# A change to a kernel

A Trainium2 kernel in Tile for eight cores. Each change is traced through the code before it is run; then its result is given, and at the end why.

## The inputs

From the reference program:

~~~python
kernel_name = 'mk_xattn_seq_d1_seqx_r4_1eb0af'
~~~

The reference program's inputs, by name, type and shape, before any split over the cores:

~~~text
x: bfloat16 [16, 128, 320]
ctx_768: bfloat16 [16, 128, 192]
L0_xattn_Wq: bfloat16 [320, 320]
L0_xattn_Wk: bfloat16 [192, 320]
L0_xattn_Wv: bfloat16 [192, 320]
L0_xattn_Wq_ca: bfloat16 [4, 320]
L0_xattn_Wk_ca: bfloat16 [192, 320]
L0_xattn_Wv_ca: bfloat16 [192, 320]
L0_xattn_Wout: bfloat16 [320, 320]
L0_xattn_b_out: bfloat16 [320]
~~~

## The kernel

This version passes the check below.

~~~python
from concourse import mybir
from concourse.ap import dram_disjoint_views
from concourse.libnrt import PhysicalAddress, get_dma_mask_from_physical
from concourse.replica_groups import logical_to_physical_core_id
BF = mybir.dt.bfloat16
F32 = mybir.dt.float32
ACT = mybir.ActivationFunctionType
ALU = mybir.AluOpType
AX = mybir.AxisListType
ENG = mybir.EngineType
SCALE = 40.0 ** -0.5
def input_shard_spec():
    eight = ("core_a", "core_b", "hbm")
    return {"x": (eight, None, None), "ctx_768": (eight, None, None)}
def route(arm, rank):
    first = arm.logical - arm.logical % 8
    dst = logical_to_physical_core_id(first, arm.node_id_4)
    src = logical_to_physical_core_id(first + rank, arm.node_id_4)
    return PhysicalAddress.from_phys(dst, node_id=arm.node_id_4), get_dma_mask_from_physical(src, dst)
def kernel(tc, ins, outs):
    nc = tc.nc
    out = outs[0]
    x, ctx = ins["x"], ins["ctx_768"]
    Wq, Wk, Wv = ins["L0_xattn_Wq"], ins["L0_xattn_Wk"], ins["L0_xattn_Wv"]
    Wqca, Wkca, Wvca = ins["L0_xattn_Wq_ca"], ins["L0_xattn_Wk_ca"], ins["L0_xattn_Wv_ca"]
    Wout, bout = ins["L0_xattn_Wout"], ins["L0_xattn_b_out"]
    mm = nc.tensor.matmul
    tr = nc.tensor.transpose
    vcopy = nc.vector.tensor_copy
    acopy = nc.scalar.copy
    with (
        tc.sbuf_pool(name="c", bufs=1) as cp,
        tc.psum_pool(name="ps", bufs=8) as pp,
        tc.manual_schedule(engines={ENG.PE, ENG.DVE, ENG.Activation, ENG.Pool}),
    ):
        def bank(dt=F32):
            return pp.tile([128, 512 if dt == F32 else 1024], dt, name="bank", tag="bank")
        every = [cp.tile([128, 8, 320], BF, name=f"every{b}") for b in range(2)]
        mine = [cp.tile([128, 320], BF, name=f"mine{b}") for b in range(2)]
        x_sb = cp.tile([128, 2, 384], BF, name="x_sb")
        ctx_sb = cp.tile([128, 2, 192], BF, name="ctx_sb")
        wq_sb = cp.tile([128, 3, 384], BF, name="wq_sb")
        wqca_sb = cp.tile([4, 384], BF, name="wqca_sb")
        wk_sb = cp.tile([96, 2, 320], BF, name="wk_sb")
        wv_sb = cp.tile([96, 2, 320], BF, name="wv_sb")
        wkca_sb = cp.tile([96, 2, 384], BF, name="wkca_sb")
        wvca_sb = cp.tile([96, 2, 384], BF, name="wvca_sb")
        wo_sb = cp.tile([128, 2, 320], BF, name="wo_sb")
        wo2 = [cp.tile([128, 320], BF, name=f"wo2{b}") for b in range(2)]
        nc.gpsimd.dma_start(out=wqca_sb[:, 0:320], in_=Wqca[:, :])
        nc.sync.dma_start(out=x_sb[:, :, 0:320], in_=x.rearrange("b s c -> s b c"))
        nc.sync.dma_start(out=wq_sb[:, 0:2, 0:320], in_=Wq[0:256, :].rearrange("(k p) n -> p k n", p=128))
        nc.sync.dma_start(out=wq_sb[0:64, 2, 0:320], in_=Wq[256:320, :])
        nc.sync.dma_start(out=ctx_sb[:], in_=ctx.rearrange("b s c -> s b c"))
        nc.sync.dma_start(out=wk_sb[:], in_=Wk.rearrange("(k p) n -> p k n", p=96))
        nc.sync.dma_start(out=wv_sb[:], in_=Wv.rearrange("(k p) n -> p k n", p=96))
        nc.sync.dma_start(out=wkca_sb[:, :, 0:320], in_=Wkca.rearrange("(k p) n -> p k n", p=96))
        nc.sync.dma_start(out=wvca_sb[:, :, 0:320], in_=Wvca.rearrange("(k p) n -> p k n", p=96))
        nc.sync.dma_start(out=wo_sb[:], in_=Wout[0:256, :].rearrange("(k p) n -> p k n", p=128))
        warm = cp.tile([128, 1], F32, name="warm")
        zeros = cp.tile([128, 512], BF, name="zeros")
        ident = cp.tile([128, 128], BF, name="ident")
        ones = cp.tile([128, 128], BF, name="ones")
        mask = cp.tile([128, 3, 8], BF, name="mask")
        rsel = cp.tile([128, 128], BF, name="rsel")
        wqg = cp.tile([128, 3, 8, 64], BF, name="wqg")
        wkp = cp.tile([96, 2, 8, 64], BF, name="wkp")
        V = [cp.tile([124, 8, 41], BF, name=f"V{b}") for b in range(2)]
        X1 = [cp.tile([128, 8, 41], BF, name=f"X1{b}") for b in range(2)]
        U = [cp.tile([128, 384], BF, name=f"U{k}") for k in range(4)]
        nc.vector.memset(warm[:], 0.0)
        nc.scalar.activation(out=warm[:], in_=warm[:], func=ACT.Exp)
        nc.vector.memset(zeros[:], 0.0)
        nc.vector.memset(x_sb[:, :, 320:384], 0.0)
        nc.vector.memset(wq_sb[:, :, 320:384], 0.0)
        nc.vector.memset(wq_sb[64:128, 2, 0:320], 0.0)
        nc.vector.memset(wqca_sb[:, 320:384], 0.0)
        nc.vector.memset(wqg[:, :, :, 40:64], 0.0)
        nc.vector.memset(wkp[:, :, :, 40:64], 0.0)
        nc.vector.memset(wkca_sb[:, :, 320:384], 0.0)
        nc.vector.memset(wvca_sb[:, :, 320:384], 0.0)
        for b in range(2):
            nc.vector.memset(wo2[b][64:128, :], 0.0)
            nc.sync.dma_start(out=wo2[b][0:64, :], in_=Wout[256:320, :])
            nc.sync.dma_start(out=wo2[b][96:97, :], in_=bout[:].unsqueeze(0))
        for b in range(2):
            nc.vector.memset(X1[b][:, :, 40:41], 1.0)
            nc.vector.memset(V[b][:, :, 40:41], 1.0)
        nc.gpsimd.memset(ones[:], 1.0)
        nc.gpsimd.memset(rsel[:], 0.0)
        nc.gpsimd.affine_select(out=ident[:], in_=ones[:], pattern=[[-1, 128]], compare_op=ALU.is_equal, fill=0.0, base=0, channel_multiplier=1)
        nc.gpsimd.affine_select(out=mask[:], in_=ones[:, 0:24].rearrange("p (a b) -> p a b", a=3), pattern=[[128, 3], [-40, 8]], compare_op=ALU.is_ge, fill=0.0, base=0, channel_multiplier=1)
        nc.gpsimd.affine_select(out=mask[:], in_=mask[:], pattern=[[-128, 3], [40, 8]], compare_op=ALU.is_ge, fill=0.0, base=39, channel_multiplier=-1)
        nc.gpsimd.affine_select(out=rsel[:], in_=rsel[:], pattern=[[-1, 128]], compare_op=ALU.not_equal, fill=1.0, base=40 - 124, channel_multiplier=1)
        nc.gpsimd.affine_select(out=rsel[:], in_=rsel[:], pattern=[[-1, 128]], compare_op=ALU.not_equal, fill=1.0, base=104 - 124, channel_multiplier=1)
        nc.gpsimd.affine_select(out=rsel[:], in_=rsel[:], pattern=[[0, 128]], compare_op=ALU.is_ge, fill=0.0, base=-124, channel_multiplier=1)
        for k in range(4):
            nc.gpsimd.memset(U[k][:, 320:384], 0.0)
        for b in range(2):
            nc.gpsimd.memset(U[2 + b][:, 352:353], 1.0)
        w = bank()
        for k in range(4):
            mm(w[:], lhsT=zeros[:, 0:128], rhs=zeros[:], start=(k == 0), stop=(k == 3))
        xT = [cp.tile([128, 3, 128], BF, name=f"xT{b}") for b in range(2)]
        step = {}
        ps0 = {}
        def x_flip(b):
            t = ps0[b] = bank(BF)
            for c in range(3):
                tr(t[:, c * 128:(c + 1) * 128], x_sb[:, b, c * 128:(c + 1) * 128], ident[:])
        def wqca_flip():
            t = ps0["wc"] = bank(BF)
            for c in range(3):
                tr(t[:, 4 * c:4 * c + 4], wqca_sb[:, c * 128:(c + 1) * 128], ident[0:4, 0:4])
        def wqca_mask():
            nc.vector.tensor_tensor(
                out=wqg[:, :, :, 40:44],
                in0=ps0["wc"][:, 0:12].rearrange("p (c t) -> p c t", c=3).unsqueeze(2).to_broadcast([128, 3, 8, 4]),
                in1=mask[:].unsqueeze(3).to_broadcast([128, 3, 8, 4]), op=ALU.mult)
        def wq_pad(c, cpy):
            cpy(out=wqg[:, c, :, 0:40], in_=wq_sb[:, c, 0:320].rearrange("p (h d) -> p h d", h=8))
        wqT = cp.tile([128, 3, 384], BF, name="wqT")
        def wq_flip(cs):
            t = bank(BF)
            for k, c in enumerate(cs):
                for n in range(3):
                    tr(t[:, (n * len(cs) + k) * 128:(n * len(cs) + k + 1) * 128], wq_sb[:, c, n * 128:(n + 1) * 128], ident[:])
            return t
        def wq_evict(t, cs, cpy):
            cpy(out=wqT[:, :, cs[0] * 128:(cs[-1] + 1) * 128], in_=t[:, 0:384 * len(cs)].rearrange("p (n c) -> p n c", n=3))
        flips = {}
        step["w01"] = lambda: flips.update({0: wq_flip((0, 1))})
        step["wcf"], step["wcm"] = wqca_flip, wqca_mask
        for b in range(2):
            step[f"xf{b}"] = lambda b=b: x_flip(b)
            step[f"xf{b}e"] = lambda cpy, b=b: cpy(out=xT[b][:].rearrange("p c s -> p (c s)"), in_=ps0[b][:, 0:384])
            step[f"x1{b}"] = lambda cpy, b=b: cpy(out=X1[b][:, :, 0:40], in_=x_sb[:, b, 0:320].rearrange("p (h d) -> p h d", h=8))
        for c in range(3):
            step[f"pad{c}"] = lambda cpy, c=c: wq_pad(c, cpy)
        for c in range(2):
            step[f"kp{c}"] = lambda cpy, c=c: cpy(out=wkp[:, c, :, 0:40], in_=wk_sb[:, c, :].rearrange("p (h d) -> p h d", h=8))
        QG = [cp.tile([128, 4, 128], BF, name=f"QG{b}") for b in range(2)]
        KT = [cp.tile([128, 4, 124], BF, name=f"KT{b}") for b in range(2)]
        cT = cp.tile([96, 2, 2, 128], BF, name="cT")
        caZ = cp.tile([128, 2, 128], BF, name="caZ")
        ca_sb = cp.tile([128, 48], BF, name="ca_sb")
        cabd = cp.tile([128, 3, 4, 8, 4], BF, name="cabd")
        M2 = cp.tile([128, 3, 2, 32], BF, name="M2")
        def qg_steps(b, h):
            ps = []
            def project():
                t = bank()
                ps.append(t)
                for p in range(2 * h, 2 * h + 2):
                    for c in range(3):
                        mm(t[:, (p % 2) * 128:(p % 2) * 128 + 128], lhsT=wqg[:, c, 2 * p:2 * p + 2, :].rearrange("p a d -> p (a d)"),
                           rhs=xT[b][:, c, :], start=(c == 0), stop=(c == 2))
            step[f"qg{b}{h}"] = project
            step[f"qg{b}{h}e"] = lambda cpy: cpy(out=QG[b][:, 2 * h:2 * h + 2, :].rearrange("p a s -> p (a s)"), in_=ps[0][:, 0:256])
        def ctx_steps():
            ps = {}
            def rows():
                t = ps["ca"] = bank()
                mm(t[:, 0:256].rearrange("p (b j e) -> p b j e", b=2, e=2), lhsT=rsel[:],
                   rhs=ctx_sb[:].rearrange("p b (j e) -> p b j e", e=3)[:, :, :, 0:2], start=True, stop=True)
                mm(t[:, 0:256].rearrange("p (b s) -> p b s", b=2)[:, :, 127], lhsT=rsel[:], rhs=ctx_sb[:, :, 191], start=True, stop=True)
            def flip():
                t = ps["cT"] = bank(BF)
                for c in range(2):
                    for b in range(2):
                        tr(t[0:96, (2 * c + b) * 128:(2 * c + b + 1) * 128], ctx_sb[:, b, c * 96:(c + 1) * 96], ident[:])
            step["ca"], step["cT"] = rows, flip
            step["cae"] = lambda cpy: cpy(out=caZ[:].rearrange("p b s -> p (b s)"), in_=ps["ca"][:, 0:256])
            step["cTe"] = lambda cpy: cpy(out=cT[:].rearrange("p c b s -> p (c b s)"), in_=ps["cT"][0:96, 0:512])
        def kv_steps(b):
            ps = {}
            def keys():
                t = ps["k"] = bank()
                for p in range(4):
                    for c in range(2):
                        mm(t[:, p * 124:(p + 1) * 124], lhsT=wkp[:, c, 2 * p:2 * p + 2, :].rearrange("p a d -> p (a d)"),
                           rhs=cT[:, c, b, 0:124], start=(c == 0), stop=(c == 1))
            def vals():
                t = ps["v"] = bank()
                for c in range(2):
                    mm(t[0:124, 0:320], lhsT=cT[:, c, b, 0:124], rhs=wv_sb[:, c, :], start=(c == 0), stop=(c == 1))
            step[f"k{b}"], step[f"v{b}"] = keys, vals
            step[f"k{b}e"] = lambda cpy: cpy(out=KT[b][:].rearrange("p a s -> p (a s)"), in_=ps["k"][:, 0:496])
            step[f"v{b}e"] = lambda cpy: cpy(out=V[b][:, :, 0:40], in_=ps["v"][0:124, 0:320].rearrange("p (h d) -> p h d", h=8))
        def weight_steps():
            ps = {}
            def ca_kv():
                t = ps["ckv"] = bank()
                for n in range(3):
                    for kv, w in ((0, wkca_sb), (1, wvca_sb)):
                        for c in range(2):
                            mm(t[:, 16 * n + 8 * kv:16 * n + 8 * kv + 8], lhsT=w[:, c, n * 128:(n + 1) * 128], rhs=cT[:, c, :, 124:128],
                               start=(c == 0), stop=(c == 1))
            def per_head():
                for n in range(3):
                    nc.gpsimd.tensor_tensor(
                        out=cabd[:, n, :, :, :],
                        in0=ca_sb[:, 16 * n:16 * n + 16].rearrange("p (g t) -> p g t", g=4).unsqueeze(2).to_broadcast([128, 4, 8, 4]),
                        in1=mask[:, n, :].unsqueeze(1).unsqueeze(3).to_broadcast([128, 4, 8, 4]), op=ALU.mult)
            def m2():
                t = ps["m2"] = bank()
                for c in range(3):
                    for n in range(3):
                        mm(t[:, c * 64:(c + 1) * 64], lhsT=wqT[:, n, c * 128:(c + 1) * 128],
                           rhs=cabd[:, n, 0:2, :, :].rearrange("p b h t -> p (b h t)"), start=(n == 0), stop=(n == 2))
            def w2():
                t = ps["w2"] = bank()
                for n in range(3):
                    mm(t[:, 0:320], lhsT=cabd[:, n, :, :, :].rearrange("p k h t -> p (k h t)"),
                       rhs=wo_sb[:, n, :] if n < 2 else wo2[0][:], start=(n == 0), stop=(n == 2))
            step["w01e"] = lambda cpy: wq_evict(flips[0], (0, 1), cpy)
            step["w2f"] = lambda: flips.update({1: wq_flip((2,))})
            step["w2fe"] = lambda cpy: wq_evict(flips[1], (2,), cpy)
            step["ckv"], step["cabd"], step["m2"], step["w2"] = ca_kv, per_head, m2, w2
            step["ckve"] = lambda cpy: cpy(out=ca_sb[:], in_=ps["ckv"][:, 0:48])
            step["m2e"] = lambda cpy: cpy(out=M2[:].rearrange("p c b j -> p (c b j)"), in_=ps["m2"][:, 0:192])
            for b in range(2):
                step[f"w2e{b}"] = lambda cpy, b=b: cpy(out=wo2[b][64:96, :], in_=ps["w2"][64 + 32 * b:96 + 32 * b, 0:320])
        uT = {}
        def unit_steps(b, main):
            nk = 124 if main else 128
            name = f"{'AM'[main]}{b}"
            u = U[2 * main + b]
            m = [cp.tile([128, 4], BF, name=f"m{name}{i}") for i in range(2)]
            PT = [cp.tile([128, 4, 128], BF, name=f"PT{name}{i}") for i in range(2)]
            rec = cp.tile([128, 8], F32, name=f"rec{name}")
            uT[name] = cp.tile([128, 3, 128], BF, name=f"uT{name}")
            ps = {}
            def q_op(i, p):
                return QG[b][64 * i:64 * i + 40, p, :] if main else caZ[64 * i:64 * i + 64, b, :]
            def k_op(i, p):
                return KT[b][64 * i:64 * i + 40, p, :] if main else QG[b][64 * i:64 * i + 64, p, :]
            def scores():
                sa = ps["sa"] = [bank(), bank()]
                if main:
                    for p in range(4):
                        for i in range(2):
                            mm(sa[i][:, p * nk:(p + 1) * nk], lhsT=q_op(i, p), rhs=k_op(i, p), start=True, stop=True)
                else:
                    for i in range(2):
                        mm(sa[i][:], lhsT=q_op(i, 0), rhs=QG[b][64 * i:64 * i + 64, :, :].rearrange("p a s -> p (a s)"), start=True, stop=True)
            def flipped():
                st = ps["st"] = [bank(), bank()]
                for p in range(4):
                    for i in range(2):
                        mm(st[i][0:nk, p * 128:(p + 1) * 128], lhsT=k_op(i, p), rhs=q_op(i, p), start=(p == 0), stop=False)
            def row_max(i):
                nc.vector.tensor_reduce(out=m[i][:], in_=ps["sa"][i][:, 0:4 * nk].rearrange("q (p k) -> q p k", p=4),
                                        axis=AX.X, op=ALU.max, negate=True)
            def less_max(i):
                for p in range(4):
                    mm(ps["st"][i][0:nk, p * 128:(p + 1) * 128], lhsT=m[i][:, p:p + 1].to_broadcast([128, nk]), rhs=ident[:],
                       start=False, stop=(p == 3))
            def exps(i):
                nc.scalar.activation(out=PT[i][0:nk].rearrange("k p q -> k (p q)"), in_=ps["st"][i][0:nk, :], func=ACT.Exp, scale=SCALE)
            def values():
                vv = (V if main else X1)[b]
                ps["av"] = bank()
                for i in range(2):
                    for p in range(4):
                        h = 2 * p + i
                        mm(ps["av"][:, h * 41:(h + 1) * 41], lhsT=PT[i][0:nk, p, :], rhs=vv[0:nk, h, :], start=True, stop=True)
            def av():
                return ps["av"][:, 0:328].rearrange("q (h d) -> q h d", h=8)
            def norm():
                nc.vector.tensor_tensor(out=u[:, 0:320].rearrange("q (h d) -> q h d", h=8), in0=av()[:, :, 0:40],
                                        in1=rec[:].unsqueeze(2).to_broadcast([128, 8, 40]), op=ALU.mult)
            def flip():
                t = ps["fl"] = bank(BF)
                for c in range(3):
                    tr(t[:, c * 128:(c + 1) * 128], u[:, c * 128:(c + 1) * 128], ident[:])
            step[name + "sa"], step[name + "st"] = scores, flipped
            for i in range(2):
                step[f"{name}mx{i}"] = lambda i=i: row_max(i)
                step[f"{name}sub{i}"] = lambda i=i: less_max(i)
                step[f"{name}ex{i}"] = lambda i=i: exps(i)
            step[name + "av"], step[name + "nm"], step[name + "fl"] = values, norm, flip
            step[name + "rc"] = lambda: nc.vector.reciprocal(out=rec[:], in_=av()[:, :, 40])
            step[name + "uT"] = lambda cpy: cpy(out=uT[name][:].rearrange("p c s -> p (c s)"), in_=ps["fl"][:, 0:384])
        def ca_softmax_steps(b):
            m2, z2, r2 = (cp.tile([128, 8], F32, name=f"{n}{b}") for n in ("m2", "z2", "r2"))
            d2, e2 = (cp.tile([128, 8, 4], F32, name=f"{n}{b}") for n in ("d2", "e2"))
            ps = {}
            def scores():
                t = ps["s"] = bank()
                for c in range(3):
                    mm(t[:, 0:32], lhsT=uT[f"A{b}"][:, c, :], rhs=M2[:, c, b, :], start=(c == 0), stop=(c == 2))
            def s2():
                return ps["s"][:, 0:32].rearrange("q (g t) -> q g t", t=4)
            def wide(t):
                return t[:].unsqueeze(2).to_broadcast([128, 8, 4])
            step[f"s2_{b}"] = scores
            step[f"sm{b}"] = lambda: nc.vector.tensor_reduce(out=m2[:], in_=s2(), axis=AX.X, op=ALU.max)
            step[f"sd{b}"] = lambda: nc.vector.tensor_tensor(out=d2[:], in0=s2(), in1=wide(m2), op=ALU.subtract)
            step[f"se{b}"] = lambda: nc.scalar.activation(out=e2[:], in_=d2[:], func=ACT.Exp, scale=SCALE)
            step[f"sz{b}"] = lambda: nc.vector.tensor_reduce(out=z2[:], in_=e2[:], axis=AX.X, op=ALU.add)
            step[f"sr{b}"] = lambda: nc.vector.reciprocal(out=r2[:], in_=z2[:])
            step[f"sp{b}"] = lambda: nc.vector.tensor_tensor(
                out=U[2 + b][:, 320:352].rearrange("q (g t) -> q g t", t=4), in0=e2[:], in1=wide(r2), op=ALU.mult)
        def out_steps(b):
            o = {}
            def cols(h):
                return slice(160 * h, 160 * h + 160)
            def residual():
                o[0] = bank()[:, 0:160]
                mm(o[0], lhsT=ident[:], rhs=x_sb[:, b, cols(0)], start=True, stop=False)
            def project(h):
                if h:
                    o[1] = bank()[:, 0:160]
                for c in range(3):
                    mm(o[h], lhsT=uT[f"M{b}"][:, c, :], rhs=wo_sb[:, c, cols(h)] if c < 2 else wo2[b][:, cols(h)],
                       start=(h == 1 and c == 0), stop=(c == 2))
            step[f"rs{b}"] = residual
            step[f"fn{b}0"], step[f"fn{b}1"] = (lambda: project(0)), (lambda: project(1))
            step[f"fe{b}0"] = lambda cpy: cpy(out=mine[b][:, cols(0)], in_=o[0])
            step[f"fe{b}1"] = lambda: nc.vector.tensor_tensor(out=mine[b][:, cols(1)], in0=o[1], in1=x_sb[:, b, cols(1)], op=ALU.add)
        for b in range(2):
            for h in range(2):
                qg_steps(b, h)
            kv_steps(b)
            for main in range(2):
                unit_steps(b, main)
            ca_softmax_steps(b)
            out_steps(b)
        ctx_steps()
        weight_steps()
        order = """
            xf0 xf1 x10:p pad0:a xf0e:v wcf pad2:p pad1:a w01 wcm x11:p xf1e:a ca kp1:p w01e:v qg11 cae:a kp0:v qg10 qg11e:a qg00
            qg10e:a qg01 qg00e:a cT qg01e:a w2f cTe:v A1sa w2fe:a A0sa A1mx0 A1st k1 A1mx1 A1sub0 k1e:a k0 A0mx1 A1sub1 A1ex0 M1sa
            A0mx0 A1ex1 A0st M1mx0 ckv k0e:a A0sub0 ckve:a A1av M1mx1 A0ex0 A0sub1 cabd M0st A1rc A0ex1 A1nm M0sa M1st M0mx1 M1sub1
            M1sub0 M0mx0 M1ex1 A0av v1 M1ex0 A0rc m2 A0nm A1fl v1e:a M0sub0 m2e:a A1uT:v A0fl M0ex0 M1av A0uT:v s2_1 M0sub1 sm1 rs1
            M1rc s2_0 sd1 w2 M1nm se1 M0ex1 rs0 sz1 v0 sm0 sr1 w2e0:a sd0 sp1 v0e:v se0 M1fl w2e1:a sz0 M1uT:v M0av sr0 M0rc fn11
            sp0 M0nm fn10 fe11 fe10:a M0fl M0uT:v fn01 fn00 fe01 fe00:a
        """.split()
        copies = {"a": acopy, "v": vcopy, "p": nc.gpsimd.tensor_copy}
        for one in order:
            name, _, eng = one.partition(":")
            if eng:
                step[name](copies[eng])
            else:
                step[name]()
        with tc.collective(replica_groups=[list(range(8))], shared_outs=[every[0][:], every[1][:]], sems=2) as cc:
            views = dram_disjoint_views(out[:, :, :], 2)
            for arm in tc.SwitchCoreId([ENG.Pool, ENG.SP]):
                rank = arm.logical % 8
                if rank == 0:
                    cc.wait_entry_barrier(synchronizes=[every[0][:], every[1][:]])
                    total = sum(route(arm, r)[1].bit_count() for r in range(1, 8))
                    for b in (1, 0):
                        nc.sync.dma_start(out=views[b][b, :, :], in_=mine[b][:])
                for b in (1, 0):
                    if rank:
                        pa, mask_ = route(arm, rank)
                        cc.remote_dma(every[b][:, rank, :], mine[b][:], remote_sem=cc.sems[b], pid=pa.pnc,
                                      routing_id=pa.rid, dma_engine_mask=mask_)
                    else:
                        cc.wait_inc(cc.sems[b], total, acquire=[every[b][:]])
                        nc.sync.dma_start(out=views[b].rearrange("(r b) s c -> b s r c", b=2)[b, :, 1:8, :], in_=every[b][:, 1:8, :])
~~~

## The check

Each version is built for the chip and then run in the instruction-level simulator with its race detector on. The run must end, and the outputs must be finite and agree with the reference within bounds. A version can fail by a data race, a semaphore race, a deadlock, NaN or inf, wrong values, a read of memory that it has not written, or a refusal by the build. The simulator fills memory that was never written with NaN and refuses most reads of bytes that still belong to an earlier tile. Tile gives a tile its slot at its first write; tiles of one tag take their slots in the order in which the code first writes them, while other ready work may be reordered; a deadlock over slots is found when the kernel is built.

## Change 1, to the kernel above

~~~diff
--- before.py
+++ after.py
@@ -252,10 +252,13 @@
             def row_max(i):
                 nc.vector.tensor_reduce(out=m[i][:], in_=ps["sa"][i][:, 0:4 * nk].rearrange("q (p k) -> q p k", p=4),
                                         axis=AX.X, op=ALU.max, negate=True)
-            def less_max(i):
+            def less_max(j):
                 for p in range(4):
-                    mm(ps["st"][i][0:nk, p * 128:(p + 1) * 128], lhsT=m[i][:, p:p + 1].to_broadcast([128, nk]), rhs=ident[:],
-                       start=False, stop=(p == 3))
+                    for i in range(2):
+                        r = i ^ j
+                        rows = slice(64 * r, 64 * r + 64)
+                        mm(ps["st"][i][0:nk, p * 128 + 64 * r:p * 128 + 64 * r + 64], lhsT=m[i][rows, p:p + 1].to_broadcast([64, nk]),
+                           rhs=ident[rows, rows], start=False, stop=(j == 1 and p == 3))
             def exps(i):
                 nc.scalar.activation(out=PT[i][0:nk].rearrange("k p q -> k (p q)"), in_=ps["st"][i][0:nk, :], func=ACT.Exp, scale=SCALE)
             def values():
@@ -330,12 +333,7 @@
         ctx_steps()
         weight_steps()
         order = """
-            xf0 xf1 x10:p pad0:a xf0e:v wcf pad2:p pad1:a w01 wcm x11:p xf1e:a ca kp1:p w01e:v qg11 cae:a kp0:v qg10 qg11e:a qg00
-            qg10e:a qg01 qg00e:a cT qg01e:a w2f cTe:v A1sa w2fe:a A0sa A1mx0 A1st k1 A1mx1 A1sub0 k1e:a k0 A0mx1 A1sub1 A1ex0 M1sa
-            A0mx0 A1ex1 A0st M1mx0 ckv k0e:a A0sub0 ckve:a A1av M1mx1 A0ex0 A0sub1 cabd M0st A1rc A0ex1 A1nm M0sa M1st M0mx1 M1sub1
-            M1sub0 M0mx0 M1ex1 A0av v1 M1ex0 A0rc m2 A0nm A1fl v1e:a M0sub0 m2e:a A1uT:v A0fl M0ex0 M1av A0uT:v s2_1 M0sub1 sm1 rs1
-            M1rc s2_0 sd1 w2 M1nm se1 M0ex1 rs0 sz1 v0 sm0 sr1 w2e0:a sd0 sp1 v0e:v se0 M1fl w2e1:a sz0 M1uT:v M0av sr0 M0rc fn11
-            sp0 M0nm fn10 fe11 fe10:a M0fl M0uT:v fn01 fn00 fe01 fe00:a
+            xf0 xf1 x10:p pad0:a xf0e:v wcf pad2:p pad1:a w01 wcm x11:p xf1e:a ca kp1:p w01e:v qg11 cae:a kp0:v qg10 qg11e:a qg00 qg10e:a qg01 qg00e:a cT qg01e:a w2f cTe:v A1sa w2fe:a A0sa A1mx0 A1st k1 A1mx1 A1sub0 A1sub1 A1ex0 A1ex1 k1e:a k0 A0mx1 M1sa A0mx0 A0st A0sub0 A0sub1 A0ex0 A0ex1 M1mx0 ckv k0e:a ckve:a A1av M1mx1 cabd M0st A1rc A1nm M0sa M1st M1sub0 M1sub1 M1ex0 M1ex1 M0mx1 M0mx0 M0sub0 M0sub1 M0ex0 M0ex1 A0av v1 A0rc m2 A0nm A1fl v1e:a m2e:a A1uT:v A0fl M1av A0uT:v s2_1 sm1 rs1 M1rc s2_0 sd1 w2 M1nm se1 rs0 sz1 v0 sm0 sr1 w2e0:a sd0 sp1 v0e:v se0 M1fl w2e1:a sz0 M1uT:v M0av sr0 M0rc fn11 sp0 M0nm fn10 fe11 fe10:a M0fl M0uT:v fn01 fn00 fe01 fe00:a
         """.split()
         copies = {"a": acopy, "v": vcopy, "p": nc.gpsimd.tensor_copy}
         for one in order:
~~~

### Trace

1. The hunks, in order.
 - `less_max(i)` becomes `less_max(j)`. Each call now issues 8 matmuls over both banks of `ps["st"]`, with contraction 64 and moving width 64. It reads `m[0]`, `m[1]` and `ident`.
 - `stop` becomes `(j == 1 and p == 3)`.
 - `order` is reflowed. In each unit `sub0 sub1 ex0 ex1` now stand together (A1, A0, M1, M0), while `M1sa`, `k1e:a`, `k0e:a` and others shift around them. No tag, shape or pool changes.

2. Indices of `less_max`, from `r = i ^ j`.
 - j=0: i=0 gives r=0, rows 0:64, bank st[0], columns p*128 to p*128+64. i=1 gives r=1, rows 64:128, bank st[1], columns p*128+64 to p*128+128.
 - j=1: i=0 gives r=1 in st[0]; i=1 gives r=0 in st[1].
 - For p=0, st[0] gets columns 0:64 then 64:128. For p=2 it gets 256:320 then 320:384. For p=3 it gets 384:448 then 448:512.
 - Over both calls every column of each bank is met once.

3. Are the values right? `lhsT=m[i][rows, p:p+1].to_broadcast([64, nk])` and `rhs=ident[rows, rows]` give out[k, q] = m[i][64r+q, p], since only the diagonal survives. That is the negated maximum of query 64r+q, as the full 128-row product gave. The half used agrees with the output columns 64r. The sum is correct.

4. Are the operands legal? Both start at partition 0 or 64 and share it, and both are bf16. Output starts at partition 0 with nk=124 or 128 columns of the array, and 64 fp32 fit one bank. `flipped` already uses operands at `64 * i`. The broadcast is a free-dimension step of 0 on a [64,1] slice. Nothing here is illegal.

5. Do the accumulation bits hold? `flipped` uses `start=(p == 0)`. The first matmul clears the 2 KiB bank, and p=1..3 overwrite where bits are clear. All 512 columns are then set, over the written quadrants. `less_max` uses `start=False`, so it adds. `stop` fires for i=0 and i=1 at j=1, p=3, the last matmul into each bank. The groups close before `exps`.

6. Are both maxima written before `sub0`, which now reads both?
 - A1: `A1mx0 ... A1mx1 A1sub0`.
 - A0: `A0mx1 M1sa A0mx0 A0st A0sub0`.
 - M1: `M1mx0`, then `M1mx1`, well before `M1sub0`.
 - M0: `M0mx1 M0mx0 M0sub0`.
 All four hold. Each `ex0` and `ex1` follows `sub1`, so no exponent reads a half-subtracted bank.

7. Do the 8 slots of tag `bank` still suffice? First writes run A1sa(2), A0sa(2), A1st(2), k1, k0, M1sa(2), A0st(2), ckv, A1av, M0st(2), M0sa(2), M1st(2), A0av, v1, m2, which is the old order.
 - At k1: A1sa, A0sa and A1st take 6, k1 the 7th; `cTe:v` and `w2fe:a` stand earlier on their engines. k0 makes 8.
 - At M1sa: A1sa is freed by `A1mx0` and `A1mx1`, which wait on nothing later.
 - At A0st: A1st is freed by `A1ex0 A1ex1`, now earlier than before. `k1e:a` follows them on ScalarE, and neither exponent needs KT[1].
 - At M1st: M0st 2, M0sa 2, M1st 2 and A1av 1 make 7, with A0st, k0 and ckv evicted by earlier ScalarE entries.
 - A0av waits at worst for M1st or M0st. Their releases `M1ex*` and `M0ex*` need only the subs and maxima, all earlier on the tensor queue and VectorE.
 No cycle appears.

8. Do the moved evictions still precede their readers? `k1e:a` precedes `M1sa`, which reads KT[1]. `k0e:a` precedes `M0st` and `M0sa`. `ckve:a` precedes `cabd`, and `cabd` precedes `m2`. These close.

9. The contraction is now 64, so row tiles matter. Which row tile writes which bank?
 - `flipped`: i=0 at row 0 writes st[0]; i=1 at row 64 writes st[1]. One row tile per bank.
 - `less_max(0)`: row 0 to st[0], row 64 to st[1]. Same pairing, so concurrent neighbours are in different banks.
 - `less_max(1)`: row 64 to st[0], row 0 to st[1]. The pairing crosses.
 The replaced code used 128 rows, which overlaps either row tile, so it could not run beside a 64-row matmul.

10. What orders the crossing? The boundary sequence is X: (p=3, row 0, st[0]); Y: (p=3, row 64, st[1]); Z: (p=0, row 64, st[0]); W: (p=0, row 0, st[1]). The new order has `A1sub0 A1sub1`, `A0sub0 A0sub1`, `M1sub0 M1sub1` and `M0sub0 M0sub1` adjacent, with nothing between.
 X and Z touch one bank on all quadrants from disjoint row tiles, as do Y and W. The Trainium skill's PSUM page says different row tiles may not access one bank at the same time, that software must synchronise them, and that such pairs raise the collision error. Both sides are on the tensor queue, and no cross-engine wait comes between.

11. Could timing save it? Z shares row tile 64 with Y, and Y is issued after X. The Trainium skill's TensorE page has matmuls starting and completing in program order, and X and Y stream the same 64 columns. Z would then trail X by about one matmul, and W trails Y similarly. That favours no real overlap, yet it is a timing argument. X and Z have no shared row group, and neither Y after X nor Z after Y orders X's completion before Z in a dependency sense. Tile supplies only queue order between two TensorE instructions, which is enough except across row tiles.

12. Are the same bytes involved too? `flipped` from row 64 writes all of st[1], and W from row 0 adds into those columns. In A1, `k1` contracts 96 rows in between and overlaps both tiles. In A0, M1 and M0 `st` is followed directly by `sub0 sub1` or by other 64-row work such as `M0sa`. The crossing at the j boundary exists in all four units regardless.

13. Weighing. Values, bits, slots, maxima and evictions all close. The open place is `r = i ^ j` at j=1, which sends the other row tile into a bank the first row tile has just written, with no semaphore. A detector that requires order between row tiles reports a PSUM conflict at `A1sub1`, the first unit. One that trusts program-order completion lets it pass. The forecast is a data race, with a pass quite possible.

Verdict before the run: it fails with a data race (chance of passing: 40 in 100).

### Result

The version failed with a data race.

~~~text
concourse.bass_interp.WorkerRaceCondition: Worker process crashed during simulation: 1 (exit code 1), 2 (exit code 1), 3 (exit code 1), 4 (exit code 1), 5 (exit code 1), 6 (exit code 1), 7 (exit code 1), 8 (exit code 1)
Worker 1 raised bass_rust.PsumBankConflict: PSUM bank conflict (core 0): PE WRITE(bank_319) and the earlier PE WRITE(bank_319) both use PSUM bank 0, partitions 0-31, and nothing orders them: the earlier instruction is PE instruction #158 and engine PE is only synchronized with PE instructions through #108. PSUM collision: two Tensor Engine matmuls from different row tiles (stationary operands at SBUF partitions 0 and 64, tiling mode 64x128) write the same PSUM bank quadrant (partitions 0-127 and 0-127) without ordering. The PE array runs different row tiles of one tiling mode concurrently; on  [cut]
Prior Instruction I-345 :  PE Matmult out=[dt.float32@bank_319_set+384:[[512, 128], [1, 64]]] in=[dt.bfloat16@ident_129_set:[[128, 64], [1, 64]], dt.bfloat16@mA10_216_set+3:[[4, 64], [0, 128]]] start_tensor_calc=False stop_tensor_calc=False tile_size=(64, 128) tile_position=(0, 0) ldweights=False  layer=timed_kernel
Current Instruction I-347 :  PE Matmult out=[dt.float32@bank_319_set+64:[[512, 128], [1, 64]]] in=[dt.bfloat16@ident_129_set+8256:[[128, 64], [1, 64]], dt.bfloat16@mA10_216_set+256:[[4, 64], [0, 128]]] start_tensor_calc=False stop_tensor_calc=False tile_size=(64, 128) tile_position=(64, 0) ldweights=False  layer=timed_kernel
Prior Instruction Traceback:
File "kernel.py", line 344, in kernel
step[name]()
File "kernel.py", line 283, in <lambda>
step[f"{name}sub{i}"] = lambda i=i: less_max(i)
File "kernel.py", line 260, in less_max
mm(ps["st"][i][0:nk, p * 128 + 64 * r:p * 128 + 64 * r + 64], lhsT=m[i][rows, p:p + 1].to_broadcast([64, nk]),
~~~

## Trying a fix

Steps 9 and 10 of the trace already found this fault. The message's I-345 is their X (row tile 0, columns from 384) and I-347 their Z (row tile 64, columns from 64), both in bank_319; PE is synchronized only through #108, short of #158. All four units need a cross-engine wait before sub1.

~~~diff
--- before.py
+++ after.py
@@ -260,6 +260,10 @@
                         mm(ps["st"][i][0:nk, p * 128 + 64 * r:p * 128 + 64 * r + 64], lhsT=m[i][rows, p:p + 1].to_broadcast([64, nk]),
                            rhs=ident[rows, rows], start=False, stop=(j == 1 and p == 3))
-            def exps(i):
-                nc.scalar.activation(out=PT[i][0:nk].rearrange("k p q -> k (p q)"), in_=ps["st"][i][0:nk, :], func=ACT.Exp, scale=SCALE)
+            def exps(j):
+                for i in range(2):
+                    r = i ^ j
+                    nc.scalar.activation(out=PT[i][0:nk, :, 64 * r:64 * r + 64],
+                                         in_=ps["st"][i][0:nk, :].rearrange("k (p q) -> k p q", p=4)[:, :, 64 * r:64 * r + 64],
+                                         func=ACT.Exp, scale=SCALE)
             def values():
                 vv = (V if main else X1)[b]
@@ -334,5 +338,10 @@
         weight_steps()
         order = """
-            xf0 xf1 x10:p pad0:a xf0e:v wcf pad2:p pad1:a w01 wcm x11:p xf1e:a ca kp1:p w01e:v qg11 cae:a kp0:v qg10 qg11e:a qg00 qg10e:a qg01 qg00e:a cT qg01e:a w2f cTe:v A1sa w2fe:a A0sa A1mx0 A1st k1 A1mx1 A1sub0 A1sub1 A1ex0 A1ex1 k1e:a k0 A0mx1 M1sa A0mx0 A0st A0sub0 A0sub1 A0ex0 A0ex1 M1mx0 ckv k0e:a ckve:a A1av M1mx1 cabd M0st A1rc A1nm M0sa M1st M1sub0 M1sub1 M1ex0 M1ex1 M0mx1 M0mx0 M0sub0 M0sub1 M0ex0 M0ex1 A0av v1 A0rc m2 A0nm A1fl v1e:a m2e:a A1uT:v A0fl M1av A0uT:v s2_1 sm1 rs1 M1rc s2_0 sd1 w2 M1nm se1 rs0 sz1 v0 sm0 sr1 w2e0:a sd0 sp1 v0e:v se0 M1fl w2e1:a sz0 M1uT:v M0av sr0 M0rc fn11 sp0 M0nm fn10 fe11 fe10:a M0fl M0uT:v fn01 fn00 fe01 fe00:a
+            xf0 xf1 x10:p pad0:a xf0e:v wcf pad2:p pad1:a w01 wcm x11:p xf1e:a ca kp1:p w01e:v qg11 cae:a kp0:v qg10 qg11e:a qg00
+            qg10e:a qg01 qg00e:a cT qg01e:a w2f cTe:v A1sa w2fe:a A0sa A1mx0 A1st k1 A1mx1 A1sub0 A1ex0 A1sub1 A1ex1 k1e:a k0
+            A0mx1 M1sa A0mx0 A0st A0sub0 A0ex0 A0sub1 A0ex1 M1mx0 ckv k0e:a ckve:a A1av M1mx1 cabd M0st A1rc A1nm M0sa M1st
+            M1sub0 M1ex0 M1sub1 M1ex1 M0mx1 M0mx0 M0sub0 M0ex0 M0sub1 M0ex1 A0av v1 A0rc m2 A0nm A1fl v1e:a m2e:a A1uT:v A0fl
+            M1av A0uT:v s2_1 sm1 rs1 M1rc s2_0 sd1 w2 M1nm se1 rs0 sz1 v0 sm0 sr1 w2e0:a sd0 sp1 v0e:v se0 M1fl w2e1:a sz0
+            M1uT:v M0av sr0 M0rc fn11 sp0 M0nm fn10 fe11 fe10:a M0fl M0uT:v fn01 fn00 fe01 fe00:a
         """.split()
         copies = {"a": acopy, "v": vcopy, "p": nc.gpsimd.tensor_copy}
~~~

After `sub0` the columns with `r == i` are complete, so `ex0` can read them. `sub1` then writes banks that ScalarE has just read, and Tile's same-bank rule should make it wait, which orders both row tiles. Slots are freed as before and no wait runs backwards. The risks are a read before `stop` is set, dependencies kept only by column rather than by bank, and a later fault that the first one hid. A pass is likely. Chance of passing: 83 in 100.

The patched version stopped with an error in the simulator.

~~~text
concourse.bass_interp.WorkerFailure: Worker process crashed during simulation: 1 (exit code 1), 2 (exit code 1), 3 (exit code 1), 4 (exit code 1), 5 (exit code 1), 6 (exit code 1), 7 (exit code 1), 8 (exit code 1)
Worker 1 raised RuntimeError: Attempt to read from psum tensor bank_319 but that data is in the middle of an accumulation group.
(The other workers' errors are in this exception's `raised`, and on stderr.)
~~~

### A second try, on top of the first

The first fault's cause stands and its message no longer shows, but the patch fell short. The new message refuses a read of bank_319 in the middle of its group: `flipped` opens it with `start=(p == 0)`, and only `j == 1 and p == 3` stops it, while the first try's `ex0` read it before `sub1`. So the wait must come without reading the bank. The `j == 0` matmuls read `m[i]`; if VectorE rewrites `m[i]` in place, that write waits for the last of them, which for `m[0]` is I-345 and for `m[1]` its neighbour. The `j == 1` matmuls then read `m[i]`, so they wait for VectorE. This orders both banks in all four units. Each exponent goes back to one whole bank after `sub1`, when its group is closed. The half-width subtraction stays.

~~~diff
--- before.py
+++ after.py
@@ -254,4 +254,7 @@
                                         axis=AX.X, op=ALU.max, negate=True)
             def less_max(j):
+                if j == 1:
+                    for i in range(2):
+                        vcopy(out=m[i][:], in_=m[i][:])
                 for p in range(4):
                     for i in range(2):
@@ -260,10 +263,6 @@
                         mm(ps["st"][i][0:nk, p * 128 + 64 * r:p * 128 + 64 * r + 64], lhsT=m[i][rows, p:p + 1].to_broadcast([64, nk]),
                            rhs=ident[rows, rows], start=False, stop=(j == 1 and p == 3))
-            def exps(j):
-                for i in range(2):
-                    r = i ^ j
-                    nc.scalar.activation(out=PT[i][0:nk, :, 64 * r:64 * r + 64],
-                                         in_=ps["st"][i][0:nk, :].rearrange("k (p q) -> k p q", p=4)[:, :, 64 * r:64 * r + 64],
-                                         func=ACT.Exp, scale=SCALE)
+            def exps(i):
+                nc.scalar.activation(out=PT[i][0:nk].rearrange("k p q -> k (p q)"), in_=ps["st"][i][0:nk, :], func=ACT.Exp, scale=SCALE)
             def values():
                 vv = (V if main else X1)[b]
@@ -339,7 +338,7 @@
         order = """
             xf0 xf1 x10:p pad0:a xf0e:v wcf pad2:p pad1:a w01 wcm x11:p xf1e:a ca kp1:p w01e:v qg11 cae:a kp0:v qg10 qg11e:a qg00
-            qg10e:a qg01 qg00e:a cT qg01e:a w2f cTe:v A1sa w2fe:a A0sa A1mx0 A1st k1 A1mx1 A1sub0 A1ex0 A1sub1 A1ex1 k1e:a k0
-            A0mx1 M1sa A0mx0 A0st A0sub0 A0ex0 A0sub1 A0ex1 M1mx0 ckv k0e:a ckve:a A1av M1mx1 cabd M0st A1rc A1nm M0sa M1st
-            M1sub0 M1ex0 M1sub1 M1ex1 M0mx1 M0mx0 M0sub0 M0ex0 M0sub1 M0ex1 A0av v1 A0rc m2 A0nm A1fl v1e:a m2e:a A1uT:v A0fl
+            qg10e:a qg01 qg00e:a cT qg01e:a w2f cTe:v A1sa w2fe:a A0sa A1mx0 A1st k1 A1mx1 A1sub0 A1sub1 A1ex0 A1ex1 k1e:a k0
+            A0mx1 M1sa A0mx0 A0st A0sub0 A0sub1 A0ex0 A0ex1 M1mx0 ckv k0e:a ckve:a A1av M1mx1 cabd M0st A1rc A1nm M0sa M1st
+            M1sub0 M1sub1 M1ex0 M1ex1 M0mx1 M0mx0 M0sub0 M0sub1 M0ex0 M0ex1 A0av v1 A0rc m2 A0nm A1fl v1e:a m2e:a A1uT:v A0fl
             M1av A0uT:v s2_1 sm1 rs1 M1rc s2_0 sd1 w2 M1nm se1 rs0 sz1 v0 sm0 sr1 w2e0:a sd0 sp1 v0e:v se0 M1fl w2e1:a sz0
             M1uT:v M0av sr0 M0rc fn11 sp0 M0nm fn10 fe11 fe10:a M0fl M0uT:v fn01 fn00 fe01 fe00:a
~~~

Each `j == 1` matmul reads a rewritten `m[i]`, and that rewrite waits for the last `j == 0` matmul on the same bank, so the row tiles are ordered through VectorE. The in-place copy covers exactly the same bytes and leaves the values alone. No bank is added, and each wait points backwards in `order`. The risks are that the detector does not take the read's completion as the matmul's, or that a later hidden fault shows. A pass is likely. Chance of passing: 86 in 100.

The patched version passed the check.

The run confirms the in-place copies of `m[i]` as the ordering, though not on a chip. They cure the fault and keep the 64-row tiles; in each unit the matmuls of `sub1` now wait for VectorE. "All four units need a cross-engine wait" is too strong: with 128-row products, as before the change, there is no second row tile to order. "The first fault's cause stands" rests on the first message; the first try's run stopped at the read, so it did not test the order of the row tiles. No other printed place needs mending.

## Why change 1 failed

The deciding rule stands in the first message and on the Trainium skill's PSUM page: different row tiles of one tiling mode may not write one bank quadrant without ordering, disjoint columns included. Tile gives two TensorE instructions queue order only. Before the change, `lhsT=m[i][:, p:p + 1].to_broadcast([128, nk])` with `rhs=ident[:]` spanned all 128 rows, so the subtraction had no second row tile.

The second message has a rule of its own, which the first try met and the change did not: the simulator refuses a read of data that is in the middle of an accumulation group. The same page says that hardware allows a synchronised read there.

On a chip, that page reports error 1004 for unordered row-tile writes at 4 or more fp32 columns, and these have 64. Whether this exact sequence overlaps, with a second row-64 matmul between the pair, is not run.

The trace in hindsight. Step 10 decided it: its X and Z are the reported pair, in `A1` as step 13 forecast. Steps 9 and 10 hold. Step 11's "the same 64 columns" holds for the count only: X streams columns 0:64 of `ident` and Y columns 64:128. The doubt of step 11, whether program order on the tensor queue is accepted between row tiles, is settled for the checker: it is not. The patched version supports the cause, since it keeps the crossing and adds the order through VectorE. Whether the writes truly overlap on a chip stays open.

To carry over. When a matmul's contraction is cut from 128 rows to 64-row halves, list for each PSUM bank which row tiles write it; two row tiles of one tiling mode in one bank quadrant need an ordering that the tensor queue alone does not give, even for disjoint columns.
